# A change to a kernel

A Trainium2 kernel in raw Bass. Each change is traced through the code before it is run; then its result is given, and at the end why.

## The inputs

The reference program's inputs, by name, type and shape:

~~~text
L0_attn_hidden_states: float32 [8, 256, 256]
L0_attn_Wi: float32 [256, 256]
L0_attn_Wf: float32 [256, 256]
L0_attn_Wg: float32 [256, 256]
L0_attn_g_norm_weight: float32 [256]
L0_attn_Wo: float32 [256, 256]
L0_ffn_gate_w: float32 [8, 256]
L0_ffn_router_bias: float32 [8]
L0_ffn_W1: float32 [8, 256, 176]
L0_ffn_W3: float32 [8, 256, 176]
L0_ffn_W2: float32 [8, 176, 256]
L0_ffn_sw1: float32 [352, 256]
L0_ffn_sw3: float32 [352, 256]
L0_ffn_sw2: float32 [256, 352]
L1_attn_Wq: float32 [256, 256]
L1_attn_bq: float32 [256]
L1_attn_Wk: float32 [256, 256]
L1_attn_bk: float32 [256]
L1_attn_Wv: float32 [256, 256]
L1_attn_bv: float32 [256]
L1_attn_Wo: float32 [256, 256]
L1_attn_bo: float32 [256]
L1_ffn_gate_w: float32 [256, 16]
L1_ffn_expert_bias: float32 [16]
L1_ffn_shared_gate_w: float32 [256, 128]
L1_ffn_shared_up_w: float32 [256, 128]
L1_ffn_shared_down_w: float32 [128, 256]
L1_ffn_experts_gate_up: float32 [16, 256, 256]
L1_ffn_experts_down: float32 [16, 128, 256]
~~~

## The kernel

This version passes the check below. Parts that the changes do not touch are left out, as marked.

~~~python
import numpy as np
import concourse.bass as bass
from concourse import mybir
from contextlib import ExitStack
F32 = mybir.dt.float32
F16 = mybir.dt.float16
I32 = mybir.dt.int32
ALU = mybir.AluOpType
ACT = mybir.ActivationFunctionType
AX = mybir.AxisListType
P = 128
D = 256
KD = D // P
R = 8
B, S = 8, 256
BT = S // P
T = B * S
NTT = T // P
GT = 4
NG = NTT // GT
GW = GT * P
EPS = 1e-5
HEADS = 4
HD = D // HEADS
SCORE_SCALE = 0.5
# ... lines 26 to 35 left out
def macaron_kernel(nc, a, out):
    ctx = ExitStack()
    with ctx:
        def sb(name, shape, dt=F32):
            return ctx.enter_context(nc.sbuf_tensor(name, shape, dt))
        def sem(name):
            return ctx.enter_context(nc.semaphore(name))
        X = sb("X", [P, NTT, D])
        XT = sb("XT", [P, KD, T])
        XN = sb("XN", [P, NTT, D])
        ident = sb("ident", [P, P])
        ones = sb("ones", [P, P])
        ones16 = sb("ones16", [P, P], F16)
        before16 = sb("before16", [P, P], F16)
        iota = sb("iota", [P, P])
        tokens16 = sb("tokens16", [P, NTT], F16)
        spare = sb("spare", [P, MOE1.TILES])
        epsc = sb("epsc", [P, 1])
        w13_at = sb("w13", [P, KD * MOE1.E * 2 * MOE1.H])
        w2_at = sb("w2", [P, MOE1.E * D])
        LAYERS = {}
        for n, m in (("f0", MOE0), ("f1", MOE1)):
            w2 = w2_at[:, :].rearrange("p (k e d) -> p k e d", k=len(m.KH), e=m.E)
            LAYERS[n] = dict(
                m=m,
                router=sb(n + "_router", [P, KD, m.E]),
                bias=sb(n + "_bias", [P, m.E]),
                w13=w13_at[:, 0:KD * m.E * 2 * m.H].rearrange("p (k e h) -> p k e h", k=KD, e=m.E),
                w2=[w2[0:kp, k] for k, kp in enumerate(m.KH)],
                s1=sb(n + "_s1", [P, KD, m.SH]),
                s3=sb(n + "_s3", [P, KD, m.SH]),
                s2=sb(n + "_s2", [P, len(m.KS), D]),
            )
        hw = {n: sb("h_" + n, [P, KD, D]) for n in ("wf", "wi", "wg", "wo")}
        hnorm = sb("h_norm", [P, KD])
        aw = {n: sb("a_" + n, [P, KD, D]) for n in ("wq", "wk", "wv", "wo")}
        abq = sb("a_bq", [P, KD])
        abk = sb("a_bk", [P, KD])
        abv = sb("a_bv", [P, D])
        abo = sb("a_bo", [P, D])
        st = sb("st", [P, NTT, 6])
# ... lines 77 to 82 stand in the diff
        ARENA = 14400
        arena = sb("arena", [P, ARENA])
        class Carve:
            def __init__(self):
                self.at = 0
            def __call__(self, *shape, dt=F32, parts=P):
                size = 1
# ... lines 90 to 115 left out
        f_hif = c(2, NTT)
        f_lof = c(2, NTT)
# ... lines 118 to 123 left out
        f_lo16 = [c(NTT, P, dt=F16) for _ in range(2)]
        f_hi16 = [c(NTT, 48, dt=F16) for _ in range(2)]
        f_tok16 = [c(NTT, 48, dt=F16) for _ in range(2)]
# ... lines 127 to 157 left out
        qz = c(2, HEADS, S)
        kT = c(2, KD, S)
        vz = c(2, BT, KD * 2 * P)
# ... lines 161 to 163 left out
        xTb = c(2, KD, S)
# ... lines 165 to 172 left out
        x_in = [sem(f"x_in{g}") for g in range(NG)]
# ... lines 174 to 177 left out
        for n in ("f0", "h", "f1", "a"):
            if n in LAYERS:
# ... lines 180 to 184 left out
                for k, kp in enumerate(L["m"].KH):
# ... lines 186 to 195 left out
        def load_now(eng, name):
            for dst, src in dict(order)[name]:
# ... lines 198 to 201 left out
        zero_q = sem("zero_q")
# ... lines 203 to 210 left out
        made, left_at = {}, {}
        def count(name, total):
            if name not in made:
                made[name], left_at[name] = sem(name), 0
            got = Count(made[name], left_at[name])
            left_at[name] += total
# ... lines 217 to 229 stand in the diff
                                              "r_hT", "r_down", "r_y")}
                lists = dict(row_in=(R, 16 * tiles // R), y_out=(R, 16 * tiles // R), y_in=(4, 16 * NG))
            elif kind == "h":
                totals |= {k: KD * NG for k in ("f_psum", "i_psum", "g_psum", "keep", "in_", "si", "sq", "t1",
                                                "t2", "scan", "gw", "so", "t3", "t")}
                totals |= dict(ms_psum=NG, ms=NG, rms=NG, o_psum=NTT)
            else:
                totals |= dict(q_psum=B, q=B * HEADS, k_psum=B, k=B * KD, xTb=B, v_psum=B, v=2 * B,
                               f_psum=B * HEADS, fT=B * KD, o_psum=B, bo=NG, exp=B * 2 * HEADS, pm=B * 2 * HEADS)
                totals |= {k: B * HEADS for k in ("s_psum", "mx", "nm", "ri", "pT_psum", "pT")}
            got = {k: count(k, n) for k, n in totals.items()}
            got |= {k: [count(f"{k}{q}", n) for q in range(copies)] for k, (copies, n) in lists.items()}
            got |= dict(kind=kind, prev=prev, mixes=mixes, before_attention=False, x_new=count(f"x_new{number % 2}", NTT))
            return got
        stages, prev = [], None
        for number, kind in enumerate(["f0", "h", "f0", "f1", "a", "f1"]):
            if prev is not None:
                prev["before_attention"] = kind == "a"
            prev = stage(number, kind, prev)
            stages.append(prev)
        out_stored = sem("out_stored")
        def known(j):
            return isinstance(j, int)
        def after(j, n):
            return not known(j) or j >= n
        def rounds(eng, tiles, body, more=0, ahead=None):
            ahead = ahead or (lambda j, n: None)
            ahead(0, 2 * R - 2)
            for j in range(2 * R - 2):
                body(j, j % R, j // R)
            with eng.Fori(1, tiles // R - 1) as i:
                ahead(R * i + R - 2, R)
                for u in range(R - 2, 2 * R - 2):
# ... lines 263 to 278 left out
        def _(sp):
            x_dram = a["x"].rearrange("(g t p) d -> g p t d", g=NG, p=P)
            def load_x(g):
                sp.dma_start(X[:, g * GT:(g + 1) * GT, :], x_dram[g]).then_inc(x_in[g], 16)
# ... lines 283 to 292 left out
            sp.dma_start(x_rows.rearrange("(n p) d -> p n d", p=P),
                         yab[0][:, 0:1, :].broadcast_to((P, MOE1.TILES, D))).then_inc(rows_set, 16)
# ... lines 295 to 298 left out
            for n, s in enumerate(stages):
                if not s["mixes"]:
                    continue
                tiles = LAYERS[s["kind"]]["m"].TILES
                sp.wait_ge(*s["rows_out"](16 * 2 * NTT))
                sp.wait_ge(*s["map_psum"](1))
                def load_rows(j, q, r):
                    if after(j, R):
                        sp.wait_ge(*s["r_xT_psum"](j - R + 1))
                    sp.dma_start(xs[q], x_rows[bass.ds(j * P, P), :]).then_inc(s["row_in"][q].sem, 16)
                rounds(sp, tiles, load_rows)
                for q in range(R):
                    sp.wait_ge(*s["y_out"][q](16 * tiles // R))
                results = y_rows[s["kind"]][0:2 * T, :].rearrange("(c t p) d -> t p c d", c=2, p=P)
                for i in range(NTT):
                    if i >= 4:
                        sp.wait_ge(*s["x_new"](i - 3))
                    sp.dma_start(yab[i % 4][:, :, :], results[i]).then_inc(s["y_in"][i % 4].sem, 16)
                if s["kind"] == "f0" and stages[n + 1]["kind"] == "f1":
                    load_now(sp, "f1_experts")
            last = stages[-1]
            out_t = out.rearrange("(g t p) d -> g p t d", g=NG, p=P)
            for g in range(NG):
                sp.wait_ge(*last["x_new"](GT * (g + 1)))
                sp.dma_start(out_t[g], X[:, g * GT:(g + 1) * GT, :]).then_inc(out_stored, 16)
            sp.wait_ge(out_stored, 16 * NG)
        @block.gpsimd
        def _(pool):
            pool.memset(epsc[:, :], EPS).then_inc(eps_set, 1)
            pool.memset(yab[0][:, 0, :], 0.0).then_inc(zeros_set, 1)
            pool.wait_ge(rows_set, 16)
            def scatter(dst, idx, src, done):
                pool.indirect_dma_start(out=dst, out_offset=bass.IndirectOffsetOnAxis(ap=idx, axis=0),
                                        in_=src, in_offset=None).then_inc(done.sem, 16)
            for s in stages:
                if s["kind"] == "a":
                    for b in range(B):
                        pool.wait_ge(*s["xT"](BT * (b + 1)))
                        if b >= 2:
                            pool.wait_ge(*s["v_psum"](b - 1))
                        pool.tensor_copy(xTb[:, b % 2], XT[:, :, b * S:(b + 1) * S]).then_inc(s["xTb"].sem, 1)
                if not s["mixes"]:
                    continue
                tiles = LAYERS[s["kind"]]["m"].TILES
                pool.wait_ge(*s["slotted"](1))
                for i in range(NTT):
                    for k in range(2):
                        scatter(x_rows, slots[:, k, i:i + 1], XN[:, i, :], s["rows_out"])
                pool.wait_ge(*s["rows"](1))
# ... lines 348 to 353 stand in the diff
                    pool.memset(qz, 0.0).then_inc(zero_q, 1)
                    pool.memset(vz, 0.0).then_inc(zero_q, 1)
# ... lines 356 to 365 stand in the diff
                               bank[t % banks][:, 0:D].rearrange("p (k n) -> p k n", k=KD),
                               ACT.Copy).then_inc(s["xT"].sem, 1)
            def mixture(s):
                L = LAYERS[s["kind"]]
                m = L["m"]
                nk = len(m.KS)
                def logits(g):
                    act.wait_ge(*s["rl_psum"](g + 1))
                    act.activation(lgT[0:m.E, :], bank[6][0:m.E, :], ACT.Copy).then_inc(s["rl_copied"].sem, 1)
                def shared_silu(first, end):
                    for n in range(first, end):
                        kp = m.KS[n % nk]
                        act.wait_ge(*s["up"](n + 1))
                        if n >= 2:
                            act.wait_ge(*s["hid"](n - 1))
# ... lines 381 to 392 stand in the diff
                def xT(j, q, r):
                    act.wait_ge(*s["r_xT_psum"](j + 1))
                    if after(j, 2):
                        act.wait_ge(*s["r_up"](j - 1))
                    act.activation(xsT[q % 2], bank[q % 2][:, 0:D].rearrange("p (k n) -> p k n", k=KD),
                                   ACT.Copy).then_inc(s["r_xT"].sem, 1)
# ... lines 399 to 403 left out
                def y(j, q, r):
                    act.wait_ge(*s["r_down"](j + 1))
                    if after(j, R):
                        act.wait_ge(*s["y_out"][q](16 * r))
                    act.activation(ys[q], bank[6 + q % 2][:, 0:D], ACT.Copy).then_inc(s["r_y"].sem, 1)
                def step(j, q, r):
                    if not known(j) or j < m.TILES:
                        silu(j, q, r)
                    if not known(j) or j + 2 < m.TILES:
                        xT(j + 2, (q + 2) % R, None)
                    if after(j, 2):
                        y(j - 2, (q - 2) % R, r if q >= 2 else r - 1)
                xT(0, 0, 0)
                xT(1, 1, 0)
                rounds(act, m.TILES, step, more=2)
            def recurrence(s):
                def first(g):
                    for c in range(KD):
# ... lines 422 to 426 left out
                        act.activation(g_in[c], bank[2][:, :], ACT.Sigmoid, scale=-1.0).then_inc(s["in_"].sem, 1)
# ... lines 428 to 433 left out
                def mean_square(g):
# ... lines 435 to 437 left out
                    act.activation(g_ms, bank[5][:, 0:GT], ACT.Sqrt, scale=1.0 / D, bias=epsc[:, :]).then_inc(s["ms"].sem, 1)
                def second(g):
                    for c in range(KD):
                        n = KD * g + c
                        act.wait_ge(*s["scan"](n + 1))
                        if after(g, 1):
# ... lines 444 to 452 stand in the diff
                        for t in range(GT):
                            copy_xT(s, g + 1, t)
                    mean_square(g)
# ... lines 456 to 461 stand in the diff
                        copy_xT(s, g, t, banks=1)
                def queries(b, side):
                    act.wait_ge(*s["q_psum"](b + 1))
                    for h in range(HEADS):
                        c, p = h // 2, h % 2
                        r = slice(p * HD, (p + 1) * HD)
                        act.activation(qz[r, side, h, :], bank[1][r, c * S:(c + 1) * S], ACT.Identity,
                                       bias=abq[r, c:c + 1]).then_inc(s["q"].sem, 1)
                def keys(b, side):
                    act.wait_ge(*s["k_psum"](b + 1))
                    for c in range(KD):
                        act.activation(kT[:, side, c, :], bank[1][:, c * S:(c + 1) * S], ACT.Identity,
                                       bias=abk[:, c:c + 1]).then_inc(s["k"].sem, 1)
                def exps(b, h):
# ... lines 476 to 479 left out
                    for q in range(BT):
                        act.activation(pm[h % 2][:, q, :], bank[2 + h % 2][:, q * S:(q + 1) * S], ACT.Exp,
                                       scale=SCORE_SCALE, bias=nm[h % 2][:, q:q + 1],
                                       accum_out=sm[h % 2][:, q:q + 1]).then_inc(s["exp"].sem, 1)
                def copy_pT(b, h):
# ... lines 485 to 488 left out
                    act.activation(pT[h % 2], bank[4 + h % 2][:, :].rearrange("p (k n) -> p k n", k=2),
                                   ACT.Copy).then_inc(s["pT"].sem, 1)
                def features(b, h, side):
                    act.wait_ge(*s["f_psum"](HEADS * b + h + 1))
                    act.activation(fT[:, side, h // 2, :], bank[6][:, (h // 2) * S:(h // 2 + 1) * S],
                                   ACT.Copy).then_inc(s["fT"].sem, 1)
                def step(b, side):
                    for h in range(HEADS):
                        if not known(b) or b < B:
                            exps(b, h)
                        if h == 0 and (not known(b) or b + 1 < B):
                            queries(b + 1, 1 - side)
                        if h == 1 and (not known(b) or b + 1 < B):
                            keys(b + 1, 1 - side)
                        pb, ph = back(b, h, 2)
                        if after(b, 1) or h >= 2:
                            if not known(b) or pb < B:
                                copy_pT(pb, ph)
                        pb, ph = back(b, h, 3)
                        if (after(b, 1) or h >= 3) and ph % 2 and (not known(b) or pb < B):
# ... lines 509 to 524 stand in the diff
                if s["mixes"]:
                    mixture(s)
                elif s["kind"] == "h":
# ... lines 528 to 533 stand in the diff
            def transpose_x(s, g, t, banks=2):
                i = GT * g + t
                pe.wait_ge(*s["xn"](i + 1))
                if i >= banks:
                    pe.wait_ge(*s["xT"](i - banks + 1))
                for k in range(KD):
                    last = pe.transpose(bank[t % banks][:, k * P:(k + 1) * P], XN[:, i, k * P:(k + 1) * P], ident[:, :])
                last.then_inc(s["xT_psum"].sem, 1)
            def mixture(s):
                L = LAYERS[s["kind"]]
                m = L["m"]
                E, nk = m.E, len(m.KS)
                def logits_back(g):
                    pe.wait_ge(*s["rl_copied"](g + 1))
                    for t in range(GT):
                        i = GT * g + t
                        last = pe.transpose(bank[7][:, i * E:(i + 1) * E], lgT[0:E, t * P:(t + 1) * P], ident[0:E, 0:E])
                    last.then_inc(s["lg_psum"].sem, 1)
                def logits(g):
                    pe.wait_ge(*s["xT"](GT * (g + 1)))
                    for k in range(KD):
                        last = pe.matmul(bank[6][0:E, :], L["router"][:, k, :], XT[:, k, g * GW:(g + 1) * GW],
                                         start=(k == 0), stop=(k == KD - 1))
                    last.then_inc(s["rl_psum"].sem, 1)
                def shared_up(first, end):
                    for n in range(first, end):
                        g, c = n // nk, n % nk
                        kp = m.KS[c]
                        if n >= 2:
                            pe.wait_ge(*s["hid"](n - 1))
                        for w, b in ((L["s1"], 2), (L["s3"], 4)):
                            for k in range(KD):
                                last = pe.matmul(bank[b + n % 2][0:kp, :], w[:, k, c * P:c * P + kp],
                                                 XT[:, k, g * GW:(g + 1) * GW], start=(k == 0), stop=(k == KD - 1))
                        last.then_inc(s["up"].sem, 1)
                def shared_down(g):
                    pe.wait_ge(*s["hid"](nk * (g + 1)))
                    for t in range(GT):
                        i = GT * g + t
                        if i >= 2:
                            pe.wait_ge(*s["shared_added"](i - 1))
                        for c, kp in enumerate(m.KS):
                            last = pe.matmul(bank[6 + i % 2][:, 0:D], f_HT[g % 3][0:kp, c, t * P:(t + 1) * P],
                                             L["s2"][0:kp, c, :], start=(c == 0), stop=(c == nk - 1))
                        last.then_inc(s["down"].sem, 1)
                def positions():
                    pe.wait_ge(*s["both"](1))
                    pos = bank[0][:, 0:(NTT + 1) * E]
                    marks = f_m16[:, 0:(NTT + 1) * E]
                    pe.matmul(pos, before16[:, :], marks, start=True, stop=False, skip_group_check=True)
                    for i in range(NTT):
                        n = NTT - i
                        last = pe.matmul(pos[:, (i + 1) * E:].rearrange("p (t e) -> p t e", e=E), ones16[:, :],
                                         marks[:, i * E:(i + 1) * E].unsqueeze(1).broadcast_to((P, n, E)),
                                         start=False, stop=(i == NTT - 1), skip_group_check=True)
                    last.then_inc(s["pos_psum"].sem, 1)
                def slot_tokens():
                    pe.wait_ge(*s["marks"](2))
                    for k in range(2):
                        for i in range(NTT):
                            last = pe.matmul(bank[1][:, k * m.TILES:(k + 1) * m.TILES], f_lo16[k][:, i, :],
                                             f_tok16[k][:, i, 0:m.TILES], start=(i == 0), stop=(i == NTT - 1))
                    last.then_inc(s["map_psum"].sem, 1)
                loaded(pe, s["kind"] + "_router")
                for g in range(NG):
                    for t in range(GT):
                        transpose_x(s, g, t)
# ... lines 601 to 612 stand in the diff
                shared_up(3 * nk, 4 * nk)
                for g in range(1, NG):
                    shared_down(g)
                def xT(j, q, r):
                    pe.wait_ge(*s["row_in"][q](16 * (r + 1)))
                    if after(j, 2):
                        pe.wait_ge(*s["r_xT"](j - 1))
# ... lines 620 to 623 left out
                def experts(j, n):
                    back = 2 if after(j, 2) else 0
                    _, held["e"] = nc.values_load_multi_w_load_instructions(
                        f_eid[0:1, bass.ds(j - back, n + back)], engines=(mybir.EngineType.PE,), min_val=0, max_val=E - 1,
                        skip_runtime_bounds_check_because="the vector engine has limited them to the experts")
                    held["first"] = j if known(j) else R - 2
                    held["back"] = back
                def expert(j, q, ago):
                    at = j - held["first"] if known(j) else (q + ago - held["first"]) % R - ago
                    return held["e"][at + held["back"]]
                def up(j, q, r):
# ... lines 635 to 638 left out
                    for k in range(KD):
                        last = pe.matmul(bank[2 + q % 2][:, 0:2 * m.H], xsT[q % 2][:, k, :],
                                         L["w13"][:, k, bass.ds(e, 1), :], start=(k == 0), stop=(k == KD - 1))
# ... lines 642 to 673 left out
            def recurrence(s):
                loaded(pe, "h")
                def project(g):
                    pe.wait_ge(*s["xT"](GT * (g + 1)))
# ... lines 678 to 722 left out
            def attention(s):
# ... lines 724 to 733 left out
                def queries(b):
                    pe.wait_ge(*s["xT"](BT * (b + 1)))
# ... lines 736 to 741 left out
                def values(b, side):
                    pe.wait_ge(*s["xTb"](b + 1))
                    if after(b, 3):
                        pe.wait_ge(*s["x_new"](BT * (b - 2)))
# ... lines 746 to 749 left out
                    last.then_inc(s["v_psum"].sem, 1)
                def scores(b, h, side):
# ... lines 752 to 754 left out
                    if after(b, 1) or h >= 2:
                        pe.wait_ge(*s["exp"](BT * (n - 1)))
# ... lines 757 to 760 left out
                def transpose_weights(b, h):
                    n = HEADS * b + h
                    pe.wait_ge(*s["pm"](BT * (n + 1)))
# ... lines 764 to 791 left out
                def step(b, side):
                    for h in range(HEADS):
# ... lines 794 to 804 left out
                        if (after(b, 1) or h >= 2) and (not known(b) or pb < B):
                            transpose_weights(pb, ph)
                        pb, ph = back(b, h, 3)
                        if (after(b, 1) or h >= 3) and (not known(b) or pb < B):
# ... lines 809 to 811 left out
                        if known(b) and b < 2:
# ... lines 813 to 819 left out
                step(B, 0)
            for s in stages:
                if s["mixes"]:
# ... lines 823 to 825 left out
                else:
                    attention(s)
        @block.vector
        def _(dve):
            def x_tile(g, t):
                return X[:, bass.ds(GT * g + t, 1), :].rearrange("p a d -> p (a d)")
# ... lines 832 to 840 stand in the diff
            def moments(s, g):
                if s["prev"] is None:
                    dve.wait_ge(x_in[g], 16)
                else:
                    if s["prev"]["mixes"]:
                        combine(s["prev"], g)
                    dve.wait_ge(*s["prev"]["x_new"](GT * (g + 1)))
                for i in range(GT * g, GT * (g + 1)):
                    dve.bn_stats(st[:, i, :], X[:, i, :]).then_inc(s["stats"].sem, 1)
                for i in range(GT * g, GT * (g + 1)):
# ... lines 851 to 867 stand in the diff
                E, nk, NT = m.E, len(m.KS), m.TILES
                steps = [0]
                def chain(ins):
                    steps[0] += 1
                    ins.then_inc(s["route"].sem, 1)
                    dve.wait_ge(*s["route"](steps[0]))
# ... lines 874 to 877 left out
                numbers = iota[:, 0:E]
                def over_experts(ap):
                    return ap.unsqueeze(2).broadcast_to((P, NTT, E))
                def choices():
                    dve.wait_ge(*s["scored"](1))
                    loaded(dve, s["kind"] + "_router")
                    chain(dve.tensor_tensor(sel, score, L["bias"][:, :].unsqueeze(1).broadcast_to((P, NTT, E)), ALU.add))
                    number = numbers.unsqueeze(1).broadcast_to((P, NTT, E))
                    for k in range(2):
                        top = f_top[:, k, :]
                        chain(dve.tensor_reduce(top, sel, AX.X, ALU.max))
                        chain(dve.tensor_tensor(tmp, sel, over_experts(top), ALU.is_equal))
                        chain(dve.scalar_tensor_tensor(tmp, number, float(E), tmp, ALU.subtract, ALU.mult))
                        chain(dve.tensor_reduce(f_sum, tmp, AX.X, ALU.min))
                        chain(dve.tensor_scalar(f_sum, f_sum, float(E), None, ALU.add))
                        chain(dve.tensor_tensor(oh[k], number, over_experts(f_sum), ALU.is_equal))
                        if k == 0:
                            chain(dve.scalar_tensor_tensor(sel, oh[0], -BIG, sel, ALU.mult, ALU.add))
                    chain(dve.memset(f_m16[:, NTT * E:(NTT + 1) * E], 0.0))
                    dve.tensor_tensor(f_m16[:, 0:NTT * E].rearrange("p (t e) -> p t e", e=E), oh[0], oh[1],
                                      ALU.add).then_inc(s["both"].sem, 1)
                def weights():
                    for k in range(2):
                        chain(dve.tensor_tensor(tmp, oh[k], score, ALU.mult))
                        chain(dve.tensor_reduce(f_top[:, k, :], tmp, AX.X, ALU.add))
                    chain(dve.tensor_tensor(f_sum, f_top[:, 0, :], f_top[:, 1, :], ALU.add))
                    if s["kind"] == "f0":
                        chain(dve.tensor_scalar(f_sum, f_sum, 1e-12, None, ALU.max))
                    else:
                        chain(dve.tensor_scalar(f_sum, f_sum, 1e-20, None, ALU.add))
                    chain(dve.reciprocal(f_sum, f_sum))
                    for k in range(2):
                        chain(dve.scalar_tensor_tensor(wts[:, k, :], f_top[:, k, :], 0.5, f_sum, ALU.mult, ALU.mult))
                def places():
# ... lines 912 to 915 left out
                    chain(dve.tensor_scalar(f_cnt[:, 0:E], total, float(P - 1), None, ALU.add))
                    chain(dve.tensor_scalar(tiles_i, f_cnt[:, 0:E], 7, None, ALU.arith_shift_right))
                    chain(dve.tensor_copy(tiles_f, tiles_i))
                    chain(dve.tensor_tensor_scan(cum, ones[:, 0:E], tiles_f, 0.0, ALU.mult, ALU.add))
                    chain(dve.tensor_tensor(base, cum, tiles_f, ALU.subtract))
                    chain(dve.tensor_scalar(base, base, float(P), None, ALU.mult))
                    chain(dve.tensor_tensor(pos, p0, base.unsqueeze(1).broadcast_to((P, NTT, E)), ALU.add))
                    for k in range(2):
                        chain(dve.tensor_tensor(tmp, oh[k], pos, ALU.mult))
                        chain(dve.tensor_reduce(f_slotf[:, k, :], tmp, AX.X, ALU.add))
# ... lines 926 to 932 stand in the diff
                    chain(dve.tensor_scalar(f_hi.rearrange(flat), si, 7, None, ALU.arith_shift_right))
# ... lines 934 to 947 stand in the diff
                    chain(dve.tensor_reduce(f_eidf[:, 0:NT], ge, AX.X, ALU.add))
                    dve.tensor_scalar(f_eid[:, 0:NT], f_eidf[:, 0:NT], float(E - 1), None, ALU.min).then_inc(s["experts"].sem, 1)
                def rows():
                    dve.wait_ge(*s["map_psum"](1))
                    both = f_map[:, :, 0:NT]
                    full, empty, second = f_full[:, 0:NT], f_empty[:, 0:NT], f_second[:, 0:NT]
                    chain(dve.tensor_copy(both, bank[1][:, 0:2 * NT].rearrange("p (k j) -> p k j", k=2)))
                    chain(dve.tensor_tensor(full, both[:, 0, :], both[:, 1, :], ALU.add))
                    chain(dve.scalar_tensor_tensor(empty, full, 0.0, spare[:, 0:NT], ALU.is_equal, ALU.mult))
                    chain(dve.tensor_scalar(second, both[:, 1, :], 0.0, float(T), ALU.is_gt, ALU.mult))
                    chain(dve.scalar_tensor_tensor(full, full, -1.0, second, ALU.add, ALU.add))
                    dve.tensor_tensor(f_rows[:, 0:NT], full, empty, ALU.add).then_inc(s["rows"].sem, 1)
                def shared_hidden(first, end):
                    for n in range(first, end):
                        g, c = n // nk, n % nk
                        kp = m.KS[c]
                        dve.wait_ge(*s["silu"](n + 1))
                        if g >= 3:
                            dve.wait_ge(*s["down"](GT * (g - 2)))
                        dve.tensor_tensor(f_HT[g % 3][0:kp, c, :], f_sg[n % 2][0:kp, :], bank[4 + n % 2][0:kp, :],
                                          ALU.mult).then_inc(s["hid"].sem, 1)
                def shared_add(g):
                    for t in range(GT):
                        i = GT * g + t
                        dve.wait_ge(*s["down"](i + 1))
                        dve.scalar_tensor_tensor(X[:, i, :], bank[6 + i % 2][:, 0:D], 0.5, X[:, i, :],
                                                 ALU.mult, ALU.add).then_inc(s["shared_added"].sem, 1)
# ... lines 975 to 988 stand in the diff
                weights()
                for g in range(1, NG):
                    shared_add(g)
                dve.wait_ge(*s["shared_added"](NTT))
                assert steps[0] == ROUTE_STEPS, steps
                def hid(j, q, r):
# ... lines 995 to 997 left out
                    dve.tensor_tensor(hh[q % 2][:, 0:m.H], sg[q % 2][:, 0:m.H], bank[2 + q % 2][:, m.H:2 * m.H],
                                      ALU.mult).then_inc(s["r_hid"].sem, 1)
                def hidT(j, q, r):
# ... lines 1001 to 1003 left out
                    for k, kp in enumerate(m.KH):
                        last = dve.tensor_copy(hT[q % 2][0:kp, k, :], bank[4 + q % 2][0:kp, k * P:(k + 1) * P])
                    last.then_inc(s["r_hT"].sem, 1)
                def step(j, q, r):
                    if after(j, 1):
                        hidT(j - 1, (q - 1) % R, None)
                    if not known(j) or j < NT:
                        hid(j, q, r)
                rounds(dve, NT, step, more=1)
            def add_out(s, g, first_bank, scale=None):
                for t in range(GT):
                    dve.wait_ge(*s["o_psum"](GT * g + t + 1))
                    psum = bank[first_bank + t % 2][:, 0:D]
                    if scale is None:
                        ins = dve.tensor_tensor(x_tile(g, t), psum, x_tile(g, t), ALU.add)
                    else:
                        ins = dve.scalar_tensor_tensor(x_tile(g, t), psum, scale[:, t:t + 1], x_tile(g, t),
                                                       ALU.mult, ALU.add)
                    ins.then_inc(s["x_new"].sem, 1)
            def recurrence(s):
                loaded(dve, "h")
                def front(g):
                    for c in range(KD):
                        n = KD * g + c
                        dve.wait_ge(*s["si"](n + 1))
                        dve.tensor_tensor(g_t1[c], g_si[c], bank[3][:, :], ALU.mult).then_inc(s["t1"].sem, 1)
                        dve.wait_ge(*s["sq"](n + 1))
                        dve.tensor_scalar(g_gw[c], bank[4][:, :], hnorm[:, c:c + 1], None, ALU.mult).then_inc(s["gw"].sem, 1)
                        dve.wait_ge(*s["t1"](n + 1))
                        dve.tensor_tensor(g_t1[c], g_t1[c], g_in[c], ALU.mult).then_inc(s["t2"].sem, 1)
                        dve.wait_ge(*s["t2"](n + 1))
                        for b in range(GW // S):
                            seq = slice(b * S, (b + 1) * S)
                            last = dve.tensor_tensor_scan(g_o[c][:, seq], g_keep[c][:, seq], g_t1[c][:, seq], 0.0,
                                                          ALU.mult, ALU.add)
                        last.then_inc(s["scan"].sem, 1)
                def back(g):
# ... lines 1041 to 1043 left out
                    for c in range(KD):
                        n = KD * g + c
                        dve.wait_ge(*s["so"](n + 1))
                        dve.tensor_tensor(g_so[c], g_o[c], g_so[c], ALU.mult).then_inc(s["t3"].sem, 1)
# ... lines 1048 to 1050 left out
                        dve.tensor_tensor(g_t[:, c, :], g_so[c], g_gw[c], ALU.mult).then_inc(s["t"].sem, 1)
                norm(s, 0)
                norm(s, 1)
                for g in range(NG):
                    front(g)
                    if g:
                        add_out(s, g - 1, 6, g_rms[g - 1])
                    if g + 2 < NG:
# ... lines 1059 to 1070 stand in the diff
                                      ALU.add).then_inc(s["bo"].sem, 1)
                def values(b, side):
                    dve.wait_ge(*s["v_psum"](b + 1))
                    if after(b, 2):
                        dve.wait_ge(*s["f_psum"](HEADS * (b - 1)))
                    for p in range(2):
                        dve.tensor_tensor(
                            vz[:, side].rearrange("p t (c n) -> p t c n", c=KD)[:, :, :, p * (P + HD):p * (P + HD) + HD],
                            bank[7][:, :].rearrange("p (t c h d) -> p t c h d", t=BT, c=KD, h=2)[:, :, :, p, :],
                            abv[:, :].rearrange("p (c h d) -> p c h d", c=KD, h=2)[:, :, p, :]
                            .unsqueeze(1).broadcast_to((P, BT, KD, HD)), ALU.add).then_inc(s["v"].sem, 1)
                def maxima(b, h):
                    n = HEADS * b + h
                    dve.wait_ge(*s["s_psum"](n + 1))
                    dve.tensor_reduce(mx[h % 2], bank[2 + h % 2][:, :].rearrange("p (q n) -> p q n", q=BT),
                                      AX.X, ALU.max).then_inc(s["mx"].sem, 1)
                    dve.wait_ge(*s["mx"](n + 1))
                    if after(b, 1) or h >= 2:
                        dve.wait_ge(*s["exp"](BT * (n - 1)))
                    dve.tensor_scalar(nm[h % 2], mx[h % 2], -SCORE_SCALE, None, ALU.mult).then_inc(s["nm"].sem, 1)
                def weights(b, h):
                    n = HEADS * b + h
                    dve.wait_ge(*s["exp"](BT * (n + 1)))
                    dve.reciprocal(ri[h % 2], sm[h % 2]).then_inc(s["ri"].sem, 1)
                    dve.wait_ge(*s["ri"](n + 1))
                    for q in range(BT):
                        dve.tensor_scalar(pm[h % 2][:, q, :], pm[h % 2][:, q, :], ri[h % 2][:, q:q + 1], None,
                                          ALU.mult).then_inc(s["pm"].sem, 1)
                def add_out(b):
                    dve.wait_ge(*s["o_psum"](b + 1))
                    dve.wait_ge(*s["bo"](NG))
                    for t in range(BT):
                        x = X[:, bass.ds(BT * b + t, 1), :].rearrange("p a d -> p (a d)")
                        dve.tensor_tensor(x, bank[7][:, t * D:(t + 1) * D], x, ALU.add).then_inc(s["x_new"].sem, 1)
# ... lines 1105 to 1124 left out
                dve.wait_ge(zero_q, 2)
# ... lines 1126 to 1193 left out
~~~

## The check

Each version is built for the chip and then run in the instruction-level simulator with its race detector on. The run must end, and the outputs must be finite and agree with the reference within bounds. A version can fail by a data race, a semaphore race, a deadlock, NaN or inf, wrong values, a read of memory that it has not written, or a refusal by the build. The simulator fills memory that was never written with NaN and refuses most reads of bytes that still belong to an earlier tile. The race detector takes semaphore waits and drains, with what follows from them, as order. Queue order serves between TensorE's matmuls and transposes, except in the row-tile case below; on another engine it does not order a compute instruction's write after an earlier compute instruction's read, whatever the distance. It also counts as data races, when nothing orders them, two engines on one PSUM bank and 32-partition quadrant, reads included; two matmuls from different row tiles of one tiling mode into one bank and quadrant; and two Pool instructions in which different Q7 cores both read or both write the same 16 partitions, the cores being counted from each operand's start partition. A wait on an engine's compute instruction covers its earlier compute instructions. Most reads of SBUF or PSUM bytes last written under another tensor's name are refused, padding included.

## Change 1, to the kernel above

~~~diff
--- before.py
+++ after.py
@@ -77,6 +77,7 @@
         mv = sb("mv", [P, NTT, 2])
         sd = sb("sd", [P, NTT])
         rs = sb("rs", [P, NTT])
+        mrs = sb("mrs", [P, NTT])
         yab = [sb(f"yab{q}", [P, 2, D]) for q in range(4)]
         wts = sb("wts", [P, 2, NTT])
         slots = sb("slots", [P, 2, NTT], I32)
@@ -217,13 +218,13 @@
             return got
         ROUTE_STEPS = 50
         def stage(number, kind, prev):
-            totals = dict(stats=NTT, aggr=NG, stdev=NG, rstd=NG, xn=NTT, xT_psum=NTT, xT=NTT)
+            totals = dict(stats=NTT, aggr=NG, stdev=NG, rstd=NG, mrs=NG, xn=NTT, xT_psum=NTT, xT=NTT)
             mixes = kind in LAYERS
             lists = {}
             if mixes:
                 m = LAYERS[kind]["m"]
                 nk, tiles = len(m.KS), m.TILES
-                totals |= dict(combined1=NTT, slotted=1, rows_out=16 * 2 * NTT, rl_psum=NG, rl_copied=NG, lg_psum=NG, scored=1,
+                totals |= dict(weighted1=NTT, combined1=NTT, slotted=1, rows_out=16 * 2 * NTT, rl_psum=NG, rl_copied=NG, lg_psum=NG, scored=1,
                                route=ROUTE_STEPS, both=1, pos_psum=1, marks=2, map_psum=1, rows=1, experts=1,
                                up=NG * nk, silu=NG * nk, hid=NG * nk, down=NTT, shared_added=NTT)
                 totals |= {k: tiles for k in ("r_xT_psum", "r_xT", "r_up", "r_silu", "r_hid", "r_hT_psum",
@@ -348,6 +349,10 @@
                 for j in range(tiles):
                     pool.wait_ge(*s["r_y"](j + 1))
                     scatter(y_rows[s["kind"]], f_rows[:, j:j + 1], ys[j % R], s["y_out"][j % R])
+                pool.wait_ge(*s["shared_added"](NTT))
+                for i in range(NTT):
+                    pool.wait_ge(*s["weighted1"](i + 1))
+                    pool.tensor_tensor(X[:, i, :], yab[i % 4][:, 0, :], X[:, i, :], ALU.add).then_inc(s["combined1"].sem, 1)
                 if s["before_attention"]:
                     for q in range(R):
                         pool.wait_ge(*s["y_out"][q](16 * tiles // R))
@@ -356,10 +361,22 @@
         @block.scalar
         def _(act):
             act.wait_ge(eps_set, 1)
+            def weight(s, g):
+                for t in range(GT):
+                    act.wait_ge(*s["y_in"][t](16 * (g + 1)))
+                    act.activation(yab[t][:, 0, :], yab[t][:, 0, :], ACT.Copy,
+                                   scale=wts[:, 0, GT * g + t:GT * g + t + 1]).then_inc(s["weighted1"].sem, 1)
             def stdev(s, g):
+                if s["prev"] is not None and s["prev"]["mixes"]:
+                    weight(s["prev"], g)
                 act.wait_ge(*s["aggr"](g + 1))
                 act.activation(sd[:, bass.ds(g * GT, GT)], mv[:, bass.ds(g * GT, GT), 1], ACT.Sqrt,
                                bias=epsc[:, :]).then_inc(s["stdev"].sem, 1)
+            def normalise(s, g):
+                act.wait_ge(*s["mrs"](g + 1))
+                for i in range(GT * g, GT * (g + 1)):
+                    act.activation(XN[:, i, :], X[:, i, :], ACT.Identity, scale=rs[:, i:i + 1],
+                                   bias=mrs[:, i:i + 1]).then_inc(s["xn"].sem, 1)
             def copy_xT(s, g, t, banks=2):
                 act.wait_ge(*s["xT_psum"](GT * g + t + 1))
                 act.activation(XT[:, :, bass.ds((GT * g + t) * P, P)],
@@ -381,12 +398,15 @@
                         act.activation(f_sg[n % 2][0:kp, :], bank[2 + n % 2][0:kp, :], ACT.Silu).then_inc(s["silu"].sem, 1)
                 stdev(s, 0)
                 stdev(s, 1)
+                normalise(s, 0)
                 for g in range(NG):
+                    if g + 1 < NG:
+                        normalise(s, g + 1)
+                    if g + 2 < NG:
+                        stdev(s, g + 2)
                     for t in range(GT):
                         copy_xT(s, g, t)
                     logits(g)
-                    if g + 2 < NG:
-                        stdev(s, g + 2)
                 act.wait_ge(*s["lg_psum"](NG))
                 act.activation(f_score[:, 0:NTT * m.E], bank[7][:, 0:NTT * m.E], ACT.Sigmoid).then_inc(s["scored"].sem, 1)
                 shared_silu(0, NG * nk)
@@ -444,9 +464,11 @@
                             act.wait_ge(*s["t"](n - KD + 1))
                         act.activation(g_so[c], g_o[c], ACT.Sigmoid).then_inc(s["so"].sem, 1)
                 stdev(s, 0)
+                normalise(s, 0)
+                stdev(s, 1)
                 for t in range(GT):
                     copy_xT(s, 0, t)
-                stdev(s, 1)
+                normalise(s, 1)
                 for g in range(NG):
                     first(g)
                     if g + 1 < NG:
@@ -456,6 +478,8 @@
                     if g + 2 < NG:
                         stdev(s, g + 2)
                     second(g)
+                    if g + 2 < NG:
+                        normalise(s, g + 2)
             def attention(s):
                 def copy_group(g):
                     for t in range(GT):
@@ -509,16 +533,20 @@
                             features(pb, ph, side if h >= 3 else 1 - side)
                         if known(b) and (b, h) == (0, 1):
                             stdev(s, 3)
+                            normalise(s, 3)
                         if known(b) and b < 2:
                             copy_xT(s, 2 + b, h, banks=1)
                 stdev(s, 0)
+                normalise(s, 0)
                 stdev(s, 1)
                 copy_group(0)
+                normalise(s, 1)
                 act.wait_ge(zero_q, 2)
                 queries(0, 0)
                 keys(0, 0)
                 stdev(s, 2)
                 copy_group(1)
+                normalise(s, 2)
                 sequences(act, step)
                 step(B, 0)
             for s in stages:
@@ -528,6 +556,8 @@
                     recurrence(s)
                 else:
                     attention(s)
+            for g in range(NG):
+                weight(stages[-1], g)
         @block.tensor
         def _(pe):
             loaded(pe, "const")
@@ -601,12 +631,11 @@
                     if g:
                         logits_back(g - 1)
                     logits(g)
+                logits_back(NG - 1)
                 loaded(pe, s["kind"] + "_shared")
-                shared_up(0, 1)
-                logits_back(NG - 1)
-                shared_up(1, nk + nk // 2)
+                shared_up(0, 2)
                 positions()
-                shared_up(nk + nk // 2, 3 * nk)
+                shared_up(2, 3 * nk)
                 pe.wait_ge(*s["scored"](1))
                 shared_down(0)
                 slot_tokens()
@@ -832,9 +861,6 @@
             def combine(s, g):
                 for t in range(GT):
                     dve.wait_ge(*s["y_in"][t](16 * (g + 1)))
-                    dve.scalar_tensor_tensor(x_tile(g, t), yab[t][:, 0, :], wts[:, 0, bass.ds(GT * g + t, 1)], x_tile(g, t),
-                                             ALU.mult, ALU.add).then_inc(s["combined1"].sem, 1)
-                for t in range(GT):
                     dve.wait_ge(*s["combined1"](GT * g + t + 1))
                     dve.scalar_tensor_tensor(x_tile(g, t), yab[t][:, 1, :], wts[:, 1, bass.ds(GT * g + t, 1)], x_tile(g, t),
                                              ALU.mult, ALU.add).then_inc(s["x_new"].sem, 1)
@@ -851,17 +877,16 @@
                     dve.wait_ge(*s["stats"](i + 1))
                     last = dve.bn_aggr(mv[:, i, :], st[:, i, :])
                 last.then_inc(s["aggr"].sem, 1)
-            def normalise(s, g):
+            def reciprocals(s, g):
                 span = slice(GT * g, GT * (g + 1))
                 dve.wait_ge(*s["stdev"](g + 1))
                 dve.reciprocal(rs[:, span], sd[:, span]).then_inc(s["rstd"].sem, 1)
                 dve.wait_ge(*s["rstd"](g + 1))
-                for i in range(GT * g, GT * (g + 1)):
-                    dve.tensor_scalar(XN[:, i, :], X[:, i, :], mv[:, i, 0:1], rs[:, i:i + 1],
-                                      ALU.subtract, ALU.mult).then_inc(s["xn"].sem, 1)
+                dve.scalar_tensor_tensor(mrs[:, span], mv[:, span, 0], -1.0, rs[:, span],
+                                         ALU.mult, ALU.mult).then_inc(s["mrs"].sem, 1)
             def norm(s, g):
                 moments(s, g)
-                normalise(s, g)
+                reciprocals(s, g)
             def mixture(s):
                 L = LAYERS[s["kind"]]
                 m = L["m"]
@@ -926,7 +951,7 @@
                     flat = "p a b -> p (a b)"
                     si, sf = slots[:, :, :].rearrange(flat), f_slotf.rearrange(flat)
                     dve.tensor_copy(si, sf).then_inc(s["slotted"].sem, 1)
-                def marks():
+                def split_slots():
                     flat = "p a b -> p (a b)"
                     si = slots[:, :, :].rearrange(flat)
                     dve.wait_ge(*s["slotted"](1))
@@ -934,14 +959,15 @@
                     chain(dve.tensor_scalar(f_lo.rearrange(flat), si, P - 1, None, ALU.bitwise_and))
                     chain(dve.tensor_copy(f_hif.rearrange(flat), f_hi.rearrange(flat)))
                     chain(dve.tensor_copy(f_lof.rearrange(flat), f_lo.rearrange(flat)))
-                    for k in range(2):
-                        chain(dve.tensor_tensor(f_hi16[k][:, :, 0:NT], iota[:, 0:NT].unsqueeze(1).broadcast_to((P, NTT, NT)),
-                                                f_hif[:, k, :].unsqueeze(2).broadcast_to((P, NTT, NT)), ALU.is_equal))
-                        chain(dve.tensor_tensor(f_tok16[k][:, :, 0:NT], f_hi16[k][:, :, 0:NT],
-                                                tokens16[:, :].unsqueeze(2).broadcast_to((P, NTT, NT)), ALU.mult))
-                        dve.tensor_tensor(f_lo16[k], iota[:, :].unsqueeze(1).broadcast_to((P, NTT, P)),
-                                          f_lof[:, k, :].unsqueeze(2).broadcast_to((P, NTT, P)),
-                                          ALU.is_equal).then_inc(s["marks"].sem, 1)
+                def mark(k):
+                    chain(dve.tensor_tensor(f_hi16[k][:, :, 0:NT], iota[:, 0:NT].unsqueeze(1).broadcast_to((P, NTT, NT)),
+                                            f_hif[:, k, :].unsqueeze(2).broadcast_to((P, NTT, NT)), ALU.is_equal))
+                    chain(dve.tensor_tensor(f_tok16[k][:, :, 0:NT], f_hi16[k][:, :, 0:NT],
+                                            tokens16[:, :].unsqueeze(2).broadcast_to((P, NTT, NT)), ALU.mult))
+                    dve.tensor_tensor(f_lo16[k], iota[:, :].unsqueeze(1).broadcast_to((P, NTT, P)),
+                                      f_lof[:, k, :].unsqueeze(2).broadcast_to((P, NTT, P)),
+                                      ALU.is_equal).then_inc(s["marks"].sem, 1)
+                def tile_experts():
                     ge = f_ge[:, 0:NT, 0:E]
                     chain(dve.tensor_tensor(ge, iota[0:1, 0:NT].unsqueeze(2).broadcast_to((1, NT, E)),
                                             f_cum[0:1, 0:E].unsqueeze(1).broadcast_to((1, NT, E)), ALU.is_ge))
@@ -975,14 +1001,21 @@
                 moments(s, 0)
                 moments(s, 1)
                 for g in range(NG):
-                    normalise(s, g)
+                    reciprocals(s, g)
                     if g + 2 < NG:
                         moments(s, g + 2)
                 choices()
-                shared_hidden(0, nk + nk // 2)
+                shared_hidden(0, 1)
                 places()
-                shared_hidden(nk + nk // 2, 3 * nk)
-                marks()
+                split_slots()
+                shared_hidden(1, 3)
+                for k in range(2):
+                    mark(k)
+                    if nk > 1:
+                        shared_hidden(3 + k, 4 + k)
+                tile_experts()
+                if nk > 1:
+                    shared_hidden(5, 3 * nk)
                 shared_add(0)
                 shared_hidden(3 * nk, 4 * nk)
                 rows()
@@ -1059,12 +1092,12 @@
                         moments(s, g + 2)
                     back(g)
                     if g + 2 < NG:
-                        normalise(s, g + 2)
+                        reciprocals(s, g + 2)
                 add_out(s, NG - 1, 6, g_rms[NG - 1])
             def attention(s):
                 loaded(dve, "a")
                 def rest(s, g):
-                    normalise(s, g)
+                    reciprocals(s, g)
                     span = slice(GT * g, GT * (g + 1))
                     dve.wait_ge(*s["xn"](GT * (g + 1)))
                     dve.tensor_tensor(X[:, span, :], X[:, span, :], abo[:, :].unsqueeze(1).broadcast_to((P, GT, D)),
~~~

### Trace

1. The hunks, in order.
- New SBUF tensor `mrs` [128, 16] fp32.
- New counts `mrs` (NG = 4 per stage) and `weighted1` (NTT = 16 per mixing stage).
- Pool: after the `y_rows` scatters, 16 adds of `yab[i % 4][:, 0, :]` into `X`, waiting on `shared_added` and `weighted1`, raising `combined1`. They stand before the `before_attention` block that memsets `qz`, `vz` and raises `zero_q`.
- ACT: `weight` scales `yab[t][:, 0, :]` in place by `wts[:, 0, ...]` and is called from `stdev`. `normalise` writes `XN` from `X`, `rs`, `mrs` and raises `xn`.
- ACT `mixture`, `recurrence`, `attention`: `normalise` calls inserted, `stdev` moved in the first two. A final `weight` loop follows the stages.
- PE `mixture`: `logits_back(3)` first, then `shared_up(0, 2)`, `positions()`, `shared_up(2, 3 * nk)`.
- DVE `combine` loses its first add; `normalise` becomes `reciprocals`, which writes `rs` and `mrs`.
- DVE `marks` is split into `split_slots`, `mark`, `tile_experts`, with `shared_hidden` calls reordered among them.

2. Space and operands. `mrs` adds 64 bytes per partition; no total can be formed. The Pool add has `X` and `yab` in SBUF, all 128 partitions from partition 0, so no PSUM operand and each core keeps its own partitions. ACT `Identity` takes [128, 1] fp32 pointers for scale and bias. `ACT.Copy` with a pointer scale is new: the Trainium skill, ScalarE activation tables, says Copy gets its own operand handling in the compiler back end but does not say whether a pointer scale is refused. This stays open. `mrs` is written by `reciprocals` before `normalise` passes `mrs(g + 1)`.

3. Counts. The `chain` calls are the same: four in `split_slots`, two per `mark(k)`, two in `tile_experts`, so `ROUTE_STEPS = 50` holds. `weighted1`: `weight` runs once per `stdev(s, g)`, g = 0..3, four increments each, 16. For the last stage the final loop gives 16. `combined1` gets 16 from Pool, `xn` 16 from ACT, `mrs` 4.

4. The combine chain, stage 0 (f0) into stage 1 (h). SP loads `yab[0..3]` for i = 0..3 after `y_out`. ACT `stdev(s, 0)` calls `weight(prev, 0)`, waits `y_in[t](16)`, and raises `weighted1` to 1..4. Pool adds tiles 0..3, `combined1` 1..4. DVE `combine` raises `x_new` 1..4. SP's load i = 4 waits `x_new(1)`, which follows `combined1(1)` and so Pool's read of `yab[0]`. Group 1: ACT `stdev(s, 0)` waits `aggr(1)`, `normalise(s, 0)` waits `mrs(1)`; DVE's `norm(s, 0)` supplies both before `norm(s, 1)`. Then `stdev(s, 1)` weights tiles 4..7. Groups 2 and 3 need `stdev(s, 2)` in trip g = 0 and `stdev(s, 3)` in trip g = 1, placed before `second(g)`; DVE's `moments(s, g + 2)` stands after `front(g)` and before `back(g)`. `second(g)` needs `scan`, given by `front(g)`. Lines 434–437 of `mean_square` are left out; no cycle shows in the printed part. Pool has nothing urgent afterwards: stage 1 gives it no work.

5. Is ACT's read of `wts` ordered? `weights()` chains on DVE before `rounds`; `y_in` follows `y_out`, `r_y`, `r_down` and so DVE's `r_hT`, which covers its earlier instructions. The next `weights()` write follows DVE's wait on `combined1`, behind `weighted1`. Pool's read of `X` follows `shared_added(16)`. Both close.

6. ACT's read of `X` against later writes. In `mixture`, `shared_add` waits `down`, behind `hid`, `up` and PE's wait on `xT`, behind `xn`. In `attention`, `rest` waits `xn(GT * (g + 1))`. In `recurrence`, `add_out` waits `o_psum`, which comes from `project_out`, behind `project` and its wait on `xT`. Each path passes through `xn`.

7. Stage 2 (f0) into stage 3 (f1). ACT: `stdev(0)`, `stdev(1)`, `normalise(0)`, `normalise(1)`, `stdev(2)`. DVE: `moments(0)`, `moments(1)`, `reciprocals(0)`, `moments(2)`. `moments(2)` calls `combine(prev, 2)`, which waits `combined1(9)`, hence `weighted1(9)`, raised only by `weight(prev, 2)` inside `stdev(s, 2)`. On ACT that call stands after `normalise(s, 1)`, which waits `mrs(2)`. On DVE the loop is `reciprocals(s, g)` then `moments(s, g + 2)`, so `reciprocals(1)`, which raises `mrs` to 2, stands after `moments(2)`. The cycle: ACT waits `mrs(2)`; DVE waits `combined1(9)` before it can raise `mrs` to 2; Pool waits `weighted1(9)`; ACT raises that only after `normalise(s, 1)`. With numbers: at this point `weighted1` is 8 above its base, `combined1` 8, `x_new` 8, `mrs` 1. No other engine raises any of them, so stage 3 cannot advance on any schedule.

8. Does the same cycle bite earlier? Stage 0 has `prev` None, so `moments` only waits `x_in`. Stage 2 follows the recurrence, which does not mix, so `moments(2)` waits only `x_new` of stage 1, already complete on DVE. In both, `reciprocals(1)` is reached, and `stdev(2)` then finds `aggr(3)`. Stage 3 is the first mixture after a mixture.

9. The reordered shared expert, met already in stage 0. PE: `shared_up(0, 2)` has no `hid` wait; `positions()` waits `both(1)` from `choices()`, which needs `scored`, from `lg_psum(4)`, issued first. DVE `shared_hidden(0, 1)` needs `silu(1)`, from `up(1)`. `places()` follows (its waits, lines 912–915, are left out). PE n = 2 waits `hid(1)`, given. DVE `shared_hidden(1, 3)` needs `up(3)`, reachable. With nk = 1 PE stops at n = 2 and DVE has done 0..2; `shared_add(0)` needs `down`, which needs `hid(1)`; `slot_tokens` needs `marks(2)`, raised earlier. With nk = 3: 3, 4 between the marks, then `shared_hidden(5, 9)`; PE n = 5 waits `hid(4)`. No cycle appears. Banks 2–5 alternate under the same `hid(n - 1)` wait; bank 0's reuse by `positions` follows the `xT` waits in `logits`.

10. `XN` rewrite against Pool's row scatters of stage 0. `normalise` of stage 1 follows `y_in`, from SP, which waited `rows_out(512)` earlier in the stage. Ordered.

11. A second cycle, stage 3 into attention. Pool's `zero_q` increments now stand after all 16 adds, which need `weighted1(16)`, hence `stdev(s, 3)`. ACT waits `zero_q` at 2 before `stdev(s, 2)`. ACT would wait on Pool and Pool on `weighted1(9)`. This hang is also certain but lies behind the one in step 7.

12. Forecast. Steps 3 to 6, 9 and 10 found no race or miscount in stages 0 to 2. A refusal of `Copy` with a pointer scale would come first but is only possible. The cycle of step 7 is certain on every schedule, at ACT's `normalise(s, 1)` in stage 3, with step 11 behind it. The run should stop in a deadlock.

Verdict before the run: it deadlocks (chance of passing: 2 in 100).

### Result

The version deadlocked.

~~~text
DeadlockException: Deadlock detected!
simulate(): machine quiescent with 30 timeline(s) still parked — deadlock:
  core 0 I-10723: parked on SemWait { wait: SyncWait { sync_type: semaphore, id: 126, ant_name: Some("combined1"), wait_mode: sem_ge_imm, wait_value: Some(25), wait_reg: None }, receive_overhead_ns: 7 }
  core 0 I-1343: parked on SemWait { wait: SyncWait { sync_type: semaphore, id: 125, ant_name: Some("weighted1"), wait_mode: sem_ge_imm, wait_value: Some(25), wait_reg: None }, receive_overhead_ns: 35 }
  core 0 I-2956: parked on SemWait { wait: SyncWait { sync_type: semaphore, id: 121, ant_name: Some("mrs"), wait_mode: sem_ge_imm, wait_value: Some(14), wait_reg: None }, receive_overhead_ns: 8 }
[cut]
~~~

## Trying a fix

Step 7 found it: `combined1` 25 and `weighted1` 25 are its ninth increments over base 16, `mrs` 14 its second over 12; the rest is cut. Weighting group g + 1 right after `stdev(g)` breaks it. Step 11's `zero_q` cycle needs the memsets before Pool's adds.

~~~diff
--- before.py
+++ after.py
@@ -332,7 +332,14 @@
                 pool.indirect_dma_start(out=dst, out_offset=bass.IndirectOffsetOnAxis(ap=idx, axis=0),
                                         in_=src, in_offset=None).then_inc(done.sem, 16)
+            def add_first(s, first, end):
+                pool.wait_ge(*s["shared_added"](NTT))
+                for i in range(first, end):
+                    pool.wait_ge(*s["weighted1"](i + 1))
+                    pool.tensor_tensor(X[:, i, :], yab[i % 4][:, 0, :], X[:, i, :], ALU.add).then_inc(s["combined1"].sem, 1)
             for s in stages:
                 if s["kind"] == "a":
                     for b in range(B):
+                        if b == 2:
+                            add_first(s["prev"], 3 * GT, NTT)
                         pool.wait_ge(*s["xT"](BT * (b + 1)))
                         if b >= 2:
@@ -350,8 +357,4 @@
                     pool.wait_ge(*s["r_y"](j + 1))
                     scatter(y_rows[s["kind"]], f_rows[:, j:j + 1], ys[j % R], s["y_out"][j % R])
-                pool.wait_ge(*s["shared_added"](NTT))
-                for i in range(NTT):
-                    pool.wait_ge(*s["weighted1"](i + 1))
-                    pool.tensor_tensor(X[:, i, :], yab[i % 4][:, 0, :], X[:, i, :], ALU.add).then_inc(s["combined1"].sem, 1)
                 if s["before_attention"]:
                     for q in range(R):
@@ -359,4 +362,5 @@
                     pool.memset(qz, 0.0).then_inc(zero_q, 1)
                     pool.memset(vz, 0.0).then_inc(zero_q, 1)
+                add_first(s, 0, 3 * GT if s["before_attention"] else NTT)
         @block.scalar
         def _(act):
@@ -368,9 +372,12 @@
                                    scale=wts[:, 0, GT * g + t:GT * g + t + 1]).then_inc(s["weighted1"].sem, 1)
             def stdev(s, g):
-                if s["prev"] is not None and s["prev"]["mixes"]:
-                    weight(s["prev"], g)
+                weighs = s["prev"] is not None and s["prev"]["mixes"]
+                if weighs and g == 0:
+                    weight(s["prev"], 0)
                 act.wait_ge(*s["aggr"](g + 1))
                 act.activation(sd[:, bass.ds(g * GT, GT)], mv[:, bass.ds(g * GT, GT), 1], ACT.Sqrt,
                                bias=epsc[:, :]).then_inc(s["stdev"].sem, 1)
+                if weighs and g + 1 < NG:
+                    weight(s["prev"], g + 1)
             def normalise(s, g):
                 act.wait_ge(*s["mrs"](g + 1))
~~~

After `aggr(g + 1)`, group g's `x_new` is already raised, so weighting group g + 1 waits only for its loads. Stage 3 then reaches `mrs(2)`. `zero_q` precedes the adds, and the last four adds follow `xTb` of batches 0 and 1, so values need not wait for them. All counts stay 16. The left-out DVE order in attention, and f1's shared-expert order not yet run, remain the risk; a pass is likelier than not. Chance of passing: 72 in 100.

The patched version passed the check.

The pass confirms that both waiting rings are gone; the patched version was not run on a chip. It cures the fault and keeps the change. Where the stage before mixes, each `stdev` but the last now makes ACT wait for the next group's loads, ahead of the `normalise` calls behind it. "All counts stay 16": `mrs` counts NG = 4. "values need not wait" holds for batches 0 and 1 only. No run tested the split at `3 * GT` alone, and whether it is needed rests on the PE and DVE orders in attention, which are left out.

## Why change 1 failed

The rule comes from the code: an engine cannot pass a `wait_ge` until the count has reached its value, so queues that wait on each other in a ring stop. In the passing kernel DVE did both adds itself, and there waited directly on neither Pool nor ACT.

A chip would hang too (not run): the Trainium skill, Debugging Trainium Hangs, names unsatisfiable semaphore waits as a cause.

The trace in hindsight. Step 7 decided the case, and step 8 placed the hang in the right stage.

Two slips. In step 4: "Lines 434–437 of `mean_square` are left out"; the gap is 435 to 437, and the `def` line is printed. In step 9: "3, 4 between the marks"; only `shared_hidden(3, 4)` stands between them, and `shared_hidden(4, 5)` follows `mark(1)`.

The doubt of step 2 is settled for the build, which accepted `ACT.Copy` with a pointer scale. The `zero_q` cycle of step 11 holds in the code but was not run: the failing version stopped before it, and the patched version raises `zero_q` ahead of the adds.

Step 5 (`r_down` behind `r_hT`), step 6 (`o_psum` behind `project`) and step 9 (the waits of `places()`, the value of `nk`) rested on left-out lines.

To carry over. When work done on one engine is split over several and a producer is folded into an existing helper, as `weight` into `stdev`, lay the queues side by side for each pair of consecutive stage kinds. Check that no wait ahead of a new increment in its queue depends, directly or through other queues, on that increment.
